# A change to a kernel

A Trainium2 kernel in raw Bass. Each change is traced through the code before it is run; then its result is given, and at the end why.

## The inputs

From the reference program:

~~~python
kernel_name = 'mk_conv_preact_d4_conv_nchw64_r2_ab813c'
~~~

The reference program's inputs, by name, type and shape:

~~~text
x: float32 [16, 32, 32, 32]
L0_conv_codebooks: float32 [8, 512, 32]
L1_conv_w_hidden: float32 [192, 32]
L1_conv_b_hidden: float32 [192]
L1_conv_w_dw: float32 [192, 3, 3]
L1_conv_b_dw: float32 [192]
L1_conv_w_proj: float32 [32, 64]
L1_conv_b_proj: float32 [32]
L1_conv_ln_w: float32 [64]
L1_conv_ln_b: float32 [64]
L2_conv_w_ud: float32 [32, 32, 9]
L2_conv_b_ud: float32 [32]
L2_conv_w_du: float32 [32, 32, 9]
L2_conv_b_du: float32 [32]
L2_conv_w_lr: float32 [32, 32, 9]
L2_conv_b_lr: float32 [32]
L2_conv_w_rl: float32 [32, 32, 9]
L2_conv_b_rl: float32 [32]
L3_conv_w_off: float32 [18, 32, 3, 3]
L3_conv_b_off: float32 [18]
L3_conv_g_gn_off: float32 [18]
L3_conv_b_gn_off: float32 [18]
L3_conv_w_dsc: float32 [32, 32, 9, 1]
L3_conv_b_dsc: float32 [32]
L3_conv_g_gn: float32 [32]
L3_conv_b_gn: float32 [32]
~~~

## The kernel

This version passes the check below. Parts that the changes do not touch are left out, as marked.

~~~python
from contextlib import ExitStack
import concourse.bass as bass
from concourse import mybir
F32 = mybir.dt.float32
BF16 = mybir.dt.bfloat16
F16 = mybir.dt.float16
U32 = mybir.dt.uint32
ALU = mybir.AluOpType
ACT = mybir.ActivationFunctionType
AX_X = mybir.AxisListType.X
P = 128
B, C, H, W = 16, 32, 32, 32
G = P // C
J = B // G
HW = H * W
BANK = 512
EPS = 1e-5
START = 1
NC, K = 8, 512
HALF = HW // 2
PAIRED = K // 2
CHUNKS = PAIRED // P
TT = HALF // P
TILES = TT * G
# ... lines 25 to 35 stand in the diff
FAR = ("pool", "act", "act", "act")
KEPT = 4
DRAIN = 5
LOWEST = -3.0e38
def prime(nc, semaphores):
    with nc.Block() as block:
        @block.sync
        def _(sp):
            for s in semaphores:
                sp.sem_inc(s, START)
def block_l0(nc, ps, X, io, const):
    ident16, iota, eps = const["ident16"], const["iota"], const["eps"]
    minus_iota, one, block_ones = const["minus_iota"], const["one"], const["block_ones"]
    with ExitStack() as ctx:
# ... lines 50 to 55 left out
        res = t("res", [P, UNITS, HALF])
# ... lines 57 to 63 left out
        csq = t("csq", [P, K], BF16)
        pick_csq = t("pick_csq", [P, NC, P])
        stage_row = t("stage_row", [P, NC, P], BF16)
        ct = t("ct", [P, NC - 1, K])
        ct_slot = t("ct_slot", [P, 2, K])
        row_slot = t("row_slot", [P, 2, P], BF16)
        cb = t("cb", [P, NC, 2, CHUNKS, C])
        cb_left = t("cb_left", [P, NC, 2, CHUNKS, C])
        cbp = t("cbp", [P, NC, 2, PARTS, CHUNKS, C], BF16)
        cbp_slot = t("cbp_slot", [P, 2, 2, PARTS, CHUNKS, C], BF16)
        gain = t("gain", [P, 2 * WIDE, PAIRED])
        scored = t("scored", [P, 3 * WIDE, PAIRED])
        top = t("top", [P, 2, TILES])
        idx8 = t("idx8", [P, 2, TILES, 8], U32)
        idx16 = t("idx16", [P, 2, TILES], F16)
        ib16 = t("ib16", [P, 2, G, HALF], F16)
# ... lines 80 to 82 left out
        product = t("product", [P, 2, HALF])
        signed = t("signed", [P, HALF])
# ... lines 85 to 93 left out
        s_csq = sem("csq")
# ... lines 95 to 102 left out
        s_res = sem("res")
        s_kept = sem("kept")
        s_score = sem("score")
        s_gain = sem("gain")
        s_top = sem("top")
        s_found = sem("found")
        s_idx = sem("idx")
        s_ibp = sem("ibp")
        s_ib = sem("ib")
# ... lines 112 to 116 left out
        s_middle = sem("middle_picked")
        s_off = sem("off_middle")
        s_product = sem("product")
        s_side = sem("side")
        s_sign = sem("sign")
        s_signed = sem("signed")
        s_out = sem("out")
        s_alone = sem("alone")
        FARS = {e: [g for g in range(G) if FAR[g] == e] for e in sorted(set(FAR))}
        def back(w, i, par, n):
            v = w - n
# ... lines 128 to 144 stand in the diff
        def _(sp):
            def load_x(j):
                for g in range(G):
                    sp.dma_start(X[C * g:C * g + C, j * HW:(j + 1) * HW],
                                 io["x"][J * g + j].rearrange("c h w -> c (h w)")).then_inc(s_x[j], 16)
            for a in range(G):
                sp.dma_start(squares[C * a:C * a + C],
                             io["codes_t"][2 * a:2 * a + 2].rearrange("s c k -> c s k")).then_inc(s_codes, 16)
            load_x(0)
            for g in range(G):
                sp.dma_start(ct_slot[C * g:C * g + C, 0, :], io["codes_t"][0]).then_inc(s_ct0, 16)
# ... lines 156 to 168 left out
            for s in range(1, NC):
                if s >= 2:
                    sp.wait_ge(s_score, START + (s - 1) * (UNITS * TILES))
                sp.dma_start(ct_slot[:, s % 2, :], ct[:, s - 1, :]).then_inc(s_slot[s % 2], 16)
                sp.dma_start(row_slot[:, s % 2, :], stage_row[:, s, :]).then_inc(s_slot[s % 2], 16)
                if s >= 2:
                    sp.wait_ge(s_middle, START + (s - 1) * UNITS)
                    load_picks(s)
            for par in range(2):
                sp.wait_ge(s_pick_slot[par], START + 16 * (NC // 2))
            sp.wait_ge(s_slot[0], START + 32 * (NC // 2 - 1))
            sp.wait_ge(s_slot[1], START + 32 * (NC // 2))
        @block.tensor
        def _(pe):
            pe.wait_ge(s_square, START + 2)
            pe.wait_ge(s_first, START + 16 * (1 + len(FIRST_CONSTS)))
            for a in range(2):
                mm = pe.matmul(ps[:, 0, :], csq_w[:, a, :], squares[:, a, :], start=(a == 0), stop=(a == 1))
            mm.then_inc(s_csqp, 1)
            pe.wait_ge(s_csq, START + 5)
            pe.wait_ge(s_row, START + 18)
# ... lines 190 to 212 stand in the diff
                    pe.wait_ge(s_in, ready)
                if g == 0:
                    pe.wait_ge(s_idx, START + v + 1)
                if g or not isinstance(v, int) or v > 0:
                    pe.wait_ge(s_ib, START + v * G + g)
                for tt in range(TT):
                    n = G * tt + g
                    mm = pe.matmul(ps[:, SPREAD, P * tt:P * (tt + 1)],
                                   idx16[:, i % 2, n:n + 1].to_broadcast([P, P]), ident16[:],
                                   start=True, stop=True)
                mm.then_inc(s_ibp, 1)
            def pick(i, par, kind, c):
                for a in range(PARTS):
                    for g in range(G):
                        mm = pe.matmul(ps[C * g:C * g + C, PICK, :],
                                       cbp_slot[:, par, kind, a, c, :],
# ... lines 229 to 258 stand in the diff
                        v, vi, vp = mid
                        pe.wait_ge(s_step, START + v + 1)
                        pick(vi, vp, 1, 0)
# ... lines 262 to 276 stand in the diff
            act.dma_start(csq_w[:], io["csq_w"]).then_inc(s_first, 16)
            for name in FIRST_CONSTS:
                act.dma_start(const[name][:], io[name]).then_inc(s_first, 16)
            act.dma_start(pick_csq[:], io["stage_row"]).then_inc(s_row, 16)
            act.dma_start(cb[:].rearrange("p s h a c -> p (s h a c)"),
                          io["codes"].rearrange("p s k c -> p (s k c)")).then_inc(s_cb, 16)
            for name in CONSTS:
                if name not in FIRST_CONSTS:
                    act.dma_start(const[name][:], io[name]).then_inc(s_in, 16)
            act.wait_ge(s_codes, START + 16 * G)
            nc.scalar.activation(squares[:], squares[:], ACT.Square).then_inc(s_square, 1)
            act.wait_ge(s_row, START + 16)
            nc.scalar.copy(row_slot[:, 0, :], pick_csq[:, 0, :]).then_inc(s_row, 1)
            nc.scalar.copy(stage_row[:], pick_csq[:]).then_inc(s_row, 1)
            act.wait_ge(s_first, START + 16 * (1 + len(FIRST_CONSTS)))
            def deviation(n, js):
                act.wait_ge(s_gn[n], START + 3 * len(js))
                nc.scalar.activation(std[:, js.start:js.stop], mv[:, js.start:js.stop, 1], ACT.Sqrt,
                                     bias=eps[:]).then_inc(s_std, 1)
            deviation(0, range(1))
            def distance(v, i, n):
                g = FARS["act"][n]
                nc.scalar.activation(away[:, n, :], ib16[:, i % 2, g, :], ACT.Abs,
                                     bias=minus_iota[:, 1:2]).then_inc(s_away, 1)
            def far(v, i, n):
# ... lines 302 to 318 stand in the diff
                        if not isinstance(v, int) or v >= KEPT:
                            act.wait_ge(s_signed, START + v - (KEPT - 1))
                        nc.scalar.copy(step[:, vi % KEPT, :], ps[:, PICK, :]).then_inc(s_step, 1)
                    if k == 1 and early:
# ... lines 323 to 339 stand in the diff
                            far(v, vi, k // 2)
                        else:
                            distance(v, vi, k // 2)
            periods(act, period, DRAIN)
        @block.gpsimd
        def _(pool):
            pool.wait_ge(s_cb, START + 16)
            nc.gpsimd.tensor_tensor(cb_left[:, :, 0], cb[:, :, 1], cb[:, :, 0], ALU.subtract).then_inc(s_cbp, 1)
            nc.gpsimd.tensor_tensor(cb_left[:, :, 1], cb[:, :, 0], cb[:, :, 1], ALU.add).then_inc(s_cbp, 1)
            pool.wait_ge(s_cbp, START + 2)
# ... lines 350 to 365 left out
            pool.wait_ge(s_in, START + 16 * (len(CONSTS) - len(FIRST_CONSTS)))
            for i in range(UNITS):
                pool.wait_ge(s_res, START + i + 1)
                xi = X[:, i * HALF:(i + 1) * HALF]
                nc.gpsimd.tensor_tensor(xi, xi, res[:, i, :], ALU.add).then_inc(s_kept, 1)
            pool.wait_ge(s_ct, START + 16 * G)
            nc.gpsimd.tensor_tensor(ct[:, :, PAIRED:], ct[:, :, PAIRED:], ct[:, :, :PAIRED],
                                    ALU.subtract).then_inc(s_diff, 1)
            def near(v, i, g):
                pool.wait_ge(s_ib, START + v * G + (g + 1))
# ... lines 376 to 393 stand in the diff
                                            ALU.subtract).then_inc(s_res, 1)
                if fresh:
                    v, vi, vp = fresh
                    near(v, vi, 3)
                    for g in FARS["pool"]:
                        nc.gpsimd.tensor_scalar(onehot[:, vi % 2, g, 1, :], ib16[:, vi % 2, g, :], iota[:, 1:2],
                                                None, ALU.is_equal).then_inc(s_far["pool"], 1)
                if early:
                    v, vi, vp = early
                    if not isinstance(v, int) or v >= 2:
                        pool.wait_ge(s_middle, START + v - 1)
                        pool.sem_inc(s_alone, 1)
                    near(v, vi, 0)
                if mid:
                    v, vi, vp = mid
                    pool.wait_ge(s_off, START + v + 1)
                    pool.sem_inc(s_alone, 1)
                    nc.gpsimd.tensor_tensor(product[:, vi % 2, :], res[:, vi, :], step[:, vi % KEPT, :],
                                            ALU.mult).then_inc(s_product, 1)
                if early:
                    near(early[0], early[1], 1)
            periods(pool, period, DRAIN)
        @block.vector
        def _(dve):
            dve.wait_ge(s_ct0, START + 16 * G)
            nc.vector.tensor_tensor(ct_slot[:, 0, PAIRED:], ct_slot[:, 0, PAIRED:], ct_slot[:, 0, :PAIRED],
                                    ALU.subtract).then_inc(s_diff0, 1)
            dve.wait_ge(s_square, START + 1)
            nc.vector.tensor_tensor(squares[:, :, PAIRED:], squares[:, :, PAIRED:], squares[:, :, :PAIRED],
                                    ALU.subtract).then_inc(s_square, 1)
            def measure(n, j):
                dve.wait_ge(s_x[j], START + 16 * G)
                for h in range(2):
                    at = j * HW + h * HALF
                    nc.vector.bn_stats(stats[:, j, h, :], X[:, at:at + HALF]).then_inc(s_gn[n], 1)
# ... lines 429 to 436 left out
            def normalise(j):
                for h in range(2):
                    at = j * HW + h * HALF
                    nc.vector.tensor_scalar(res[:, 2 * j + h, :], X[:, at:at + HALF], mv[:, j, 0:1],
                                            rstd[:, j:j + 1], ALU.subtract, ALU.mult).then_inc(s_res, 1)
# ... lines 442 to 456 left out
            nc.vector.tensor_copy(csq[:], ps[:, 0, :]).then_inc(s_csq, 1)
            dve.wait_ge(s_csq, START + 1)
            dve.wait_ge(s_first, START + 16 * (1 + len(FIRST_CONSTS)))
            nc.vector.scalar_tensor_tensor(out=csq_left[:], in0=csq[:], scalar=const["part_mask"][:, 0:1],
                                           in1=ps[:, 0, :], op0=ALU.mult, op1=ALU.add).then_inc(s_csq, 1)
            dve.wait_ge(s_csq, START + 2)
            nc.vector.tensor_copy(csq[:], csq_left[:]).then_inc(s_csq, 1)
            invert(0, first)
            normalise(0)
            dve.wait_ge(s_csq, START + 3)
            nc.vector.scalar_tensor_tensor(out=csq_left[:], in0=csq[:], scalar=const["part_mask"][:, 1:2],
# ... lines 468 to 506 stand in the diff
                xi = X[:, i * HALF:(i + 1) * HALF]
                nc.vector.tensor_tensor(xi, xi, res[:, i, :], ALU.subtract).then_inc(s_out, 1)
            dve.wait_ge(s_out, START + UNITS)
PATCH = 8
PAIRS = H // PATCH
TOKT = HW // P
HID = 6 * C
QC = 2 * C
PADW = W + 2
TAPROWS = 3 * C + 4
PIX = PATCH * PATCH
PRODS = 4 + 4 * (PIX - 4) // 2
def block_l1(nc, ps, X, io, const):
    ident, eps = const["ident"], const["eps"]
    with ExitStack() as ctx:
# ... lines 522 to 581 left out
        s_alone = sem("alone")
        LN_STEPS = 7
        ACT_TAPS = 9 - G
        def lay_tap(copy, n, j):
# ... lines 586 to 588 left out
            return copy(xt[:, kx, ky, :].rearrange("p (a b r c) -> p a b r c", a=PAIRS, b=PAIRS, r=PATCH), src)
# ... lines 590 to 592 left out
        def _(sp):
# ... lines 594 to 600 left out
            def gather(j, after):
                sp.wait_ge(s_xta, START + j * ACT_TAPS + ACT_TAPS)
                sp.sem_inc(s_alone, 1)
                sp.wait_ge(s_xtd, START + j * (9 - ACT_TAPS) + (9 - ACT_TAPS))
                sp.sem_inc(s_alone, 1)
# ... lines 606 to 617 left out
        def _(pe):
            pe.wait_ge(s_wc, START + 1)
            pe.wait_ge(s_in, START + 16 * (9 + G))
            def conv(g, j, pairs):
                if pairs[0] == 0:
                    pe.wait_ge(s_xi[g], START + j * (16 * 3) + 16 * 3)
                for py in pairs:
# ... lines 625 to 628 left out
                    for u in range(2):
                        for ky in range(3):
                            at = P * (2 * py + u)
                            mm = pe.matmul(ps[:, py % 2, HID * u:HID * (u + 1)],
                                           xi[:, ky, g, at:at + P], wc[:, ky, :],
                                           start=(ky == 0), stop=(ky == 2))
                    mm.then_inc(s_conv, 1)
            def dft(g, j, first):
# ... lines 637 to 641 left out
                for m, at in ((fa, 0), (fb, QC)):
                    for h in range(2):
                        rows = slice(PIX * h, PIX * (h + 1))
                        pe.matmul(ps[0:PRODS, 2 + 2 * h + (at > 0), :], m[rows, :],
                                  qkv[rows, g, :, at:at + QC], start=True, stop=True).then_inc(s_dft, 1)
# ... lines 647 to 660 left out
            def project(g, j):
                pe.wait_ge(s_yt, START + j * G + (g + 1))
                pe.sem_inc(s_alone, 1)
                if g == 0:
                    pe.wait_ge(s_biased, START + j * 2)
                    pe.sem_inc(s_alone, 1)
                for u in range(2):
                    rows = slice(QC * u, QC * (u + 1))
                    mm = pe.matmul(ps[C * g:C * g + C, 6 + u, :], wp[rows, :], yt[rows, :],
# ... lines 670 to 693 left out
        def _(act):
            for i, js in enumerate((range(1), range(1, J))):
                act.wait_ge(s_gn[i], START + 3 * len(js))
                nc.scalar.activation(std[:, js.start:js.stop], mv[:, js.start:js.stop, 1], ACT.Sqrt,
                                     bias=eps[:]).then_inc(s_std, 1)
                if i == 0:
                    act.wait_ge(s_xn, START + 1)
                    for n in range(ACT_TAPS):
                        lay_tap(nc.scalar.copy, n, 0).then_inc(s_xta, 1)
            act.wait_ge(s_xn, START + J)
            def copy_qkv(g, j, pairs):
                for py in pairs:
                    act.wait_ge(s_conv, START + j * (G * PAIRS) + (g * PAIRS + py + 1))
                    act.wait_ge(s_pool, START + j * (3 * G) + 3 * (g + 1))
                    nc.scalar.copy(qkv[:, g, 2 * py:2 * py + 2, :].rearrange("p t c -> p (t c)"),
                                   ps[:, py % 2, 0:2 * HID]).then_inc(s_qkv, 1)
            def copy_yt(g, j):
                act.wait_ge(s_tr, START + j * G + (g + 1))
                act.wait_ge(s_proj, START + j * G + g)
                nc.scalar.copy(yt[:], ps[:, 5, :]).then_inc(s_yt, 1)
            def add_bias(j):
                act.wait_ge(s_proj, START + j * G + G)
                act.wait_ge(s_out, START + j * PAIRS)
                for u in range(2):
                    nc.scalar.activation(biased[:, u, :], ps[:, 6 + u, :], ACT.Identity,
                                         bias=bp[:]).then_inc(s_biased, 1)
            def quarter(j, prev, last):
                for g in range(G):
                    ahead = (g + 1, j) if g + 1 < G else None if last else (0, j + 1)
                    behind = (g - 1, j) if g else None if prev is None else (G - 1, prev)
                    for h in range(2):
                        act.wait_ge(s_dft, START + j * (4 * G) + (4 * g + h + 1))
                        act.wait_ge(s_prod, START + j * (2 * G) + (max(0, 2 * g - 1 + h) if g else 0))
                        nc.scalar.copy(qf[:, h, :], ps[0:PRODS, 2 + 2 * h, :]).then_inc(s_qf, 1)
# ... lines 728 to 734 left out
                    nc.scalar.activation(pstd[:], vsum[:], ACT.Sqrt, bias=eps[:],
                                         scale=1.0 / QC).then_inc(s_pstd, 1)
# ... lines 737 to 740 left out
                    if not last:
# ... lines 742 to 744 left out
                        for n in range(3 * g, min(3 * g + 3, ACT_TAPS)):
                            lay_tap(nc.scalar.copy, n, j + 1).then_inc(s_xta, 1)
# ... lines 747 to 754 left out
        def _(pool):
            nc.gpsimd.memset(xpad[:, 0], 0.0).then_inc(s_border, 1)
            nc.gpsimd.memset(xpad[:, 1:], 0.0).then_inc(s_border, 1)
            pool.sem_inc(s_pool, 3 * G)
            pool.wait_ge(s_in, START + 16 * (9 + G))
            with pool.Fori(0, J) as j:
                for g in range(G):
# ... lines 762 to 765 left out
                    nc.gpsimd.tensor_tensor(y[1][:], y[0][:], lnw[:, None, :].to_broadcast([P, TOKT, QC]),
# ... lines 767 to 771 left out
        def _(dve):
            for i, js in enumerate((range(1), range(1, J))):
                for j in js:
                    for h in range(2):
                        at = j * HW + h * HALF
                        nc.vector.bn_stats(stats[:, j, h, :], X[:, at:at + HALF]).then_inc(s_gn[i], 1)
# ... lines 778 to 789 left out
                if i == 0:
# ... lines 791 to 794 left out
                    nc.vector.tensor_tensor(wc[:], wd[:], wh[:, None, :].to_broadcast([TAPROWS, 3, HID]),
                                            ALU.mult).then_inc(s_wc, 1)
            dve.wait_ge(s_xn, START + J)
            def add_output(j):
                xj = X[:, bass.ds(j * HW, HW)].rearrange("p (a r b c) -> p b a r c", r=PATCH, b=PAIRS, c=PATCH)
                for u in range(2):
                    dve.wait_ge(s_biased, START + j * 2 + (u + 1))
                    src = biased[:, u, :].rearrange("p (a x r c) -> p x a r c", x=2, r=PATCH, c=PATCH)
                    for x in range(2):
                        nc.vector.tensor_tensor(xj[:, 2 * u + x], xj[:, 2 * u + x], src[:, x],
                                                ALU.add).then_inc(s_out, 1)
            def quarter(j, prev, last):
                for g in range(G):
# ... lines 808 to 815 left out
                    nc.vector.tensor_reduce(msum[:], patches, AX_X, ALU.add).then_inc(s_ln, 1)
# ... lines 817 to 819 left out
                    nc.vector.tensor_tensor(cen[:], patches, mean[:, :, None].to_broadcast([P, TOKT, QC]),
                                            ALU.subtract).then_inc(s_ln, 1)
                    dve.wait_ge(s_pool, START + j * (3 * G) + (3 * G) + (3 * g + 1))
                    nc.vector.tensor_reduce(vsum[:], sq[:], AX_X, ALU.add).then_inc(s_ln, 1)
# ... lines 824 to 831 left out
                    nc.vector.tensor_tensor(y[0][:], cen[:], prstd[:, :, None].to_broadcast([P, TOKT, QC]),
                                            ALU.mult).then_inc(s_ln, 1)
                    dve.wait_ge(s_pool, START + j * (3 * G) + (3 * G) + (3 * g + 2))
                    nc.vector.tensor_tensor(y[2][:], y[1][:], lnb[:, None, :].to_broadcast([P, TOKT, QC]),
                                            ALU.add).then_inc(s_ln, 1)
# ... lines 837 to 846 left out
BLK = W // G
ROW = BLK + 2
SHIFTS = (-1, 0, 1)
STEPS = H - 1
DIRS = 4
def block_l2(nc, ps, X, io, const):
    ident, eps = const["ident"], const["eps"]
    with ExitStack() as ctx:
# ... lines 855 to 865 left out
        rows = t("rows", [P, H, B, ROW])
        columns = t("columns", [P, W, B, ROW])
        wt = t("wt", [P, DIRS, len(SHIFTS), P])
        bias = t("bias", [P, DIRS])
# ... lines 870 to 879 left out
        def line(d, n, shift=0):
            seq = rows if d < 2 else columns
# ... lines 882 to 891 left out
        def bank(turn, n, half):
            z = ps[:, 2 * n + half, :]
            if turn == 0:
                b = J * n + 2 * half
                return z.rearrange("p (j y x) -> p j y x", j=2, y=H), \
                    rows[:, :, b:b + 2, 1:1 + BLK].rearrange("p y j x -> p j y x")
# ... lines 898 to 900 left out
        def leave(copy, e, turn, half, wait):
            wait(s_turned, START + 2 * turn + half + 1)
            for n in ((0, 1) if e == "dve" else (2, 3)):
                src, dst = bank(turn, n, half)
                copy(dst, src).then_inc(s_left[e], 1)
# ... lines 906 to 908 left out
        def _(sp):
            sp.dma_start(wt[:], io["l2_w"]).then_inc(s_in, 16)
            sp.dma_start(bias[:], io["l2_b"]).then_inc(s_in, 16)
            sp.wait_ge(s_in, START + 32)
        @block.gpsimd
        def _(pool):
            nc.gpsimd.memset(rows[:], 0.0).then_inc(s_border, 1)
            nc.gpsimd.memset(columns[:], 0.0).then_inc(s_border, 1)
        @block.tensor
        def _(pe):
# ... lines 919 to 932 left out
            def step(d, i, parity, n):
                z = ps[:, parity, 0:P].rearrange("p (b x) -> p b x", b=B)
                if isinstance(i, int):
# ... lines 936 to 938 left out
                for k, shift in enumerate(SHIFTS):
# ... lines 940 to 945 left out
            for half in range(2):
                for r in range(G):
                    for q in range(G):
                        at = 1 + BLK // 2 * half
                        mm = move(2 * q + half, q, r, rows[part(q), r::4, :, at:at + BLK // 2].rearrange("p y b x -> p x b y"))
# ... lines 951 to 963 left out
        def _(act):
            act.wait_ge(s_gn, START + 3 * J)
            nc.scalar.activation(std[:], mv[:, :, 1], ACT.Sqrt, bias=eps[:]).then_inc(s_std, 1)
            act.wait_ge(s_border, START + 2)
            for turn in range(2):
                for half in range(2):
                    leave(nc.scalar.copy, "act", turn, half, act.wait_ge)
        @block.vector
        def _(dve):
            dve.sem_inc(s_line, 1)
            for j in range(J):
                for h in range(2):
                    at = j * HW + h * HALF
                    nc.vector.bn_stats(stats[:, j, h, :], X[:, at:at + HALF]).then_inc(s_gn, 1)
# ... lines 978 to 989 left out
            def step(d, i, parity, n):
# ... lines 991 to 993 left out
                nc.vector.scalar_tensor_tensor(out=row, in0=z, scalar=bias[:, d:d + 1], in1=row,
                                               op0=ALU.add, op1=ALU.max).then_inc(s_line, 1)
# ... lines 996 to 1005 left out
            for half in range(2):
                dve.wait_ge(s_turned, START + 4 + half + 1)
                for r in range(G):
                    xj = X[:, HW * 2 * half:HW * (2 * half + 2)].rearrange("p (j y r x) -> p r j y x", j=2, r=G, x=W)
                    src = ps[:, 2 * r + half, :].rearrange("p (j y x) -> p j y x", j=2, x=W)
                    nc.vector.tensor_tensor(xj[:, r], xj[:, r], src, ALU.add).then_inc(s_out, 1)
            dve.wait_ge(s_out, START + 2 * G)
SNAKE = 9
MID = SNAKE // 2
# ... lines 1015 to 1019 left out
NI, NP = len(ITEMS), len(POINTS)
NT = 2 * NI
PASSES = 2 * J
ROWS = H // 2
TERMS, SUMS, RAMPS, CUMS = 6, 6, 3, 2
SIDE, CUM, RAMP, ACC = 0, 1, 3, 6
PARTIALS = 2 * C
FIRST_OF = [next(n for n, it in enumerate(ITEMS) if it[0] == k) for k in POINTS]
LAST_OF = [max(n for n, it in enumerate(ITEMS) if it[0] == k) for k in POINTS]
RAMP_OF = {}
for _n, (_k, _m) in enumerate(ITEMS):
# ... lines 1031 to 1033 left out
NR = len(RAMP_OF)
TERM_OF = {q: t for t, q in RAMP_OF.items()}
OWN = ((0, 1), (2, 3), (4, 5), (6, 7), (8,))
def block_l3(nc, ps, X, io, const, out):
    eps = const["eps"]
    with ExitStack() as ctx:
# ... lines 1040 to 1091 left out
        s_off = sem("off")
# ... lines 1093 to 1095 left out
        s_sum = sem("sum")
# ... lines 1097 to 1121 left out
        def _(pe):
# ... lines 1123 to 1136 left out
            def running_sum(p, c):
                j, h = divmod(p, 2)
                n = p * NP + c
                if c == 0:
                    if p == 0:
                        pe.wait_ge(s_ones, START + 1)
                    pe.wait_ge(s_off, START + j + 1)
                if n >= CUMS:
                    before, point = divmod(n - CUMS, NP)
                    pe.wait_ge(s_term, START + before * NT + 2 * FIRST_OF[point] + 2)
                    if LAST_OF[point] > FIRST_OF[point]:
                        pe.wait_ge(s_ramp, START + before * NR + RAMP_OF[2 * LAST_OF[point] + 1] + 1)
                pe.matmul(ps[:, CUM + n % CUMS, :], ones[:, c, :], parts[:, j % 2, HALF * h:HALF * (h + 1)],
                          start=True, stop=True).then_inc(s_cum, 1)
            def accumulate(operands, first, last):
                for q, (k, values) in enumerate(operands):
                    for r in range(2):
                        rows = slice(PARTIALS * r, PARTIALS * (r + 1))
                        mm = pe.matmul(grid(ps[PARTIALS * q:PARTIALS * (q + 1), ACC + r, :]), w_dsc[rows, k, rows],
                                       values(rows), start=first, stop=last, skip_group_check=True)
                return mm
            def terms(p, i):
# ... lines 1159 to 1161 left out
                operands = [(ITEMS[n][0], lambda rows, b=(p * NI + n) % SUMS: grid(isum[rows, b, :]))
                            for n in (2 * i, 2 * i + 1)]
                accumulate(operands, i == 0, i == NI // 2 - 1).then_inc(s_used, 1)
            def own_rows(p, o):
                j, h = divmod(p, 2)
                at = MID + ROWS * h
                accumulate([(k, lambda rows, k=k: xe[rows, j, at:at + ROWS, k:k + W]) for k in OWN[o]], False, False)
# ... lines 1169 to 1250 left out
        def _(act):
            for i, js in enumerate((range(1), range(1, J))):
                act.wait_ge(s_gn[i], START + 3 * len(js))
                nc.scalar.activation(std[:, js.start:js.stop], xmv[:, js.start:js.stop, 1], ACT.Sqrt,
                                     bias=eps[:]).then_inc(s_std, 1)
            act.wait_ge(s_in, START + 16 * LOADS3)
            nc.scalar.copy(ones[:], sums[:]).then_inc(s_ones, 1)
            def copy_raw(norm, j, h):
                if norm == 0:
                    act.wait_ge(s_conv, START + j * 2 + (h + 1))
                    if j and h == 0:
                        act.wait_ge(s_off, START + j)
# ... lines 1263 to 1266 left out
                nc.scalar.activation(raw[:, norm, HALF * h:HALF * (h + 1)], ps[:, SIDE, :], ACT.Identity,
                                     bias=cols[:, 3 * norm:3 * norm + 1]).then_inc(s_raw[norm], 1)
            def group_std(norm, j):
                act.wait_ge(s_gavg[norm], START + j * 2 + 2)
                nc.scalar.activation(gstat[:, norm, 2:3], ps[:, SIDE, 1:2], ACT.Sqrt,
                                     bias=eps[:]).then_inc(s_gstd[norm], 1)
            def offsets(j):
                act.wait_ge(s_gs[0], START + j * GS + GS)
                if j:
                    act.wait_ge(s_off, START + j)
                nc.scalar.activation(off[:], raw[:, 0, :], ACT.Tanh, bias=gstat[:, 0, 5:6],
                                     scale=gstat[:, 0, 4:5]).then_inc(s_rounded, 1)
                act.wait_ge(s_rounded, START + 3 * j + 1)
                nc.scalar.copy(rounded[:], off[:]).then_inc(s_rounded, 1)
            def middle_part(j):
                act.wait_ge(s_left, START + 2 * j + 1)
                nc.scalar.copy(rounded[:], left[:]).then_inc(s_rounded, 1)
            def all_parts(j):
# ... lines 1285 to 1287 left out
                nc.scalar.copy(parts[:, j % 2, :], off[:]).then_inc(s_off, 1)
            def output(j):
# ... lines 1290 to 1292 left out
                nc.scalar.activation(y[:], raw[:, 1, :], ACT.Relu, bias=gstat[:, 1, 5:6],
                                     scale=gstat[:, 1, 4:5]).then_inc(s_y, 1)
            def copy_partial(p):
# ... lines 1296 to 1298 left out
                for r in range(2):
                    nc.scalar.copy(partial[:, r, :], ps[:, ACC + r, :]).then_inc(s_partial, 1)
# ... lines 1301 to 1306 left out
            for p in range(PASSES):
                j, h = divmod(p, 2)
                for n, (k, m) in enumerate(ITEMS):
                    if m:
# ... lines 1311 to 1313 left out
                        for e, sign in enumerate((1.0, -1.0)):
                            q = p * NR + RAMP_OF[2 * n + e]
                            if q >= RAMPS:
                                before, of = divmod(q - RAMPS, NR)
                                act.wait_ge(s_term, START + before * NT + TERM_OF[of] + 1)
                            nc.scalar.activation(ps[:, RAMP + q % RAMPS, :], ps[:, CUM + (p * NP + c) % CUMS, :],
                                                 ACT.Relu, bias=minus[:, m:m + 1], scale=sign).then_inc(s_ramp, 1)
# ... lines 1321 to 1351 left out
        def _(pool):
# ... lines 1353 to 1379 left out
            for p in range(PASSES):
                j, h = divmod(p, 2)
                for n in range(NI):
# ... lines 1383 to 1387 left out
                    nc.gpsimd.tensor_tensor(isum[:, it % SUMS, :], term[:, t0, :], term[:, t0 + 1, :],
                                            ALU.add).then_inc(s_sum, 1)
                    if j + 1 < J and n == 3:
                        slope(j + 1) if h == 0 else bow(j + 1)
                    if h == 1 and j and n == 19:
                        pool.wait_ge(s_y, START + j)
                        xj = X[:, (j - 1) * HW:j * HW]
                        nc.gpsimd.tensor_tensor(xj, xj, y[:], ALU.add).then_inc(s_out, 1)
        @block.vector
        def _(dve):
            for i, js in enumerate((range(1), range(1, J))):
                for j in js:
                    for h in range(2):
                        at = j * HW + h * HALF
                        nc.vector.bn_stats(xstats[:, j, h, :], X[:, at:at + HALF]).then_inc(s_gn[i], 1)
# ... lines 1403 to 1409 left out
                for j in js:
                    for dst, done in ((xz[:, j, 1:H + 1, 1:W + 1], s_xz), (xe[:, j, MID:MID + H, MID:MID + W], s_xe)):
                        nc.vector.tensor_scalar(dst, grid(X[:, j * HW:(j + 1) * HW]), xmv[:, j, 0:1],
                                                rstd[:, j:j + 1], ALU.subtract, ALU.mult).then_inc(done, 1)
# ... lines 1414 to 1420 left out
            def spread_of(norm, j):
# ... lines 1422 to 1425 left out
                nc.vector.tensor_scalar(g[:, 0:1], mv[:, norm, 0:1], g[:, 7:8], None, ALU.add).then_inc(s_gs[norm], 1)
                dve.wait_ge(s_gs[norm], START + j * GS + 5)
                nc.vector.tensor_scalar(g[:, 1:2], g[:, 0:1], g[:, 0:1], mv[:, norm, 1:2],
                                        ALU.mult, ALU.add).then_inc(s_gs[norm], 1)
            def gain_of(norm, j):
# ... lines 1431 to 1437 left out
                nc.vector.tensor_scalar(g[:, 5:6], g[:, 4:5], g[:, 7:8], cols[:, 3 * norm + 2:3 * norm + 3],
                                        ALU.mult, ALU.add).then_inc(s_gs[norm], 1)
            def first_left(j):
                dve.wait_ge(s_rounded, START + 3 * j + 2)
                nc.vector.scalar_tensor_tensor(out=left[:], in0=rounded[:], scalar=part_mask[:, 0:1], in1=off[:],
                                               op0=ALU.mult, op1=ALU.add).then_inc(s_left, 1)
# ... lines 1444 to 1453 left out
            for p in range(PASSES):
                j, h = divmod(p, 2)
                for n, (k, m) in enumerate(ITEMS):
# ... lines 1457 to 1461 left out
                    for e in range(2):
# ... lines 1463 to 1470 left out
                        if m == 0:
                            at = MID - e + ROWS * h
# ... lines 1473 to 1476 left out
                        else:
                            at = MID + (-m if e else m) - 1 + ROWS * h
# ... lines 1479 to 1513 left out
CONSTS = ["ident", "ident16", "iota", "eps", "minus_iota", "one", "block_ones", "part_mask", "minus_tiny"]
# ... lines 1515 to 1533 left out
def lay_out(inputs, np):
# ... lines 1535 to 1606 left out
    at = np.arange(P)
# ... lines 1608 to 1613 left out
def build_program(nc, io, out):
    with ExitStack() as ctx:
# ... lines 1616 to 1618 left out
        ps = ctx.enter_context(nc.psum_tensor("ps", [P, 8, BANK], F32))
        const = {name: t("c_" + name, list(io[name].shape), io[name].dtype) for name in CONSTS}
# ... lines 1621 to 1624 left out
def kernel(**inputs):
# ... lines 1626 to 1630 left out
    io = {n: nc.dram_tensor("in_" + n, a.shape, mybir.dt.from_np(a.dtype), kind="ExternalInput").ap()
# ... lines 1632 to 1636 left out
~~~

## The check

Each version is built for the chip and then run in the instruction-level simulator with its race detector on. The run must end, and the outputs must be finite and agree with the reference within bounds. A version can fail by a data race, a semaphore race, a deadlock, NaN or inf, wrong values, a read of memory that it has not written, or a refusal by the build. The simulator fills memory that was never written with NaN and refuses most reads of bytes that still belong to an earlier tile.

## Change 1, to the kernel above

~~~diff
--- before.py
+++ after.py
@@ -25,11 +25,12 @@
 UNITS = 2 * J
 ALL = UNITS * NC
 PARTS = 3
-GROUPS = (3, 3, 3, 3, 2, 2)
-SLOTS = len(GROUPS)
-FIRST = [sum(GROUPS[:k]) for k in range(SLOTS)]
-END = [sum(GROUPS[:k + 1]) for k in range(SLOTS)]
-WIDE = max(GROUPS)
+WIDE = 3
+STAGE_TILES = UNITS * TILES
+GROUPS = -(-STAGE_TILES // WIDE)
+END = [min(WIDE * (g + 1), STAGE_TILES) for g in range(GROUPS)]
+OWNED = [[g for g in range(GROUPS) if WIDE * g // TILES == i] for i in range(UNITS)]
+SLOTS = max(len(o) for o in OWNED)
 MISC = 2 * WIDE
 SPREAD, PICK = MISC, MISC + 1
 FIRST_CONSTS = ("part_mask", "eps")
@@ -128,17 +129,27 @@
             if isinstance(v, int) and not 0 <= v < ALL:
                 return None
             return v, (i - n) % UNITS, par if i >= n else 1 - par
+        def slot(w, i, k):
+            if k >= len(OWNED[i]):
+                return None
+            g = OWNED[i][k]
+            return g, (w - i) * TILES, range(WIDE * g, END[g])
+        def opening(w, i):
+            return isinstance(w, int) and w == i
+        def before(tiles, g, n):
+            return tiles + (END[g - n] if g >= n else END[g - n] - STAGE_TILES)
         def periods(eng, period, drain):
             for i in range(UNITS):
-                period(i, i, True, 0, None)
+                period(i, i, True, 0, None, 0)
             with eng.Fori(0, (NC - 2) // 2) as q:
                 for u in range(2):
                     for i in range(UNITS):
-                        period(q * (2 * UNITS) + (UNITS * (1 + u) + i), i, True, 1 - u, q + 1)
+                        period(q * (2 * UNITS) + (UNITS * (1 + u) + i), i, True, 1 - u, q + 1,
+                               q * (2 * GROUPS) + GROUPS * (1 + u))
             for i in range(UNITS):
-                period(ALL - UNITS + i, i, True, 1, NC // 2)
+                period(ALL - UNITS + i, i, True, 1, NC // 2, GROUPS * (NC - 1))
             for i in range(drain):
-                period(ALL + i, i, False, 0, None)
+                period(ALL + i, i, False, 0, None, None)
         prime(nc, semaphores)
         block = ctx.enter_context(nc.Block())
         @block.sync
@@ -190,23 +201,22 @@
             pe.wait_ge(s_diff0, START + 1)
             ready = START + 16 * (len(CONSTS) - len(FIRST_CONSTS))
             def scores(w, i, par, k):
-                at = WIDE * (k % 2)
+                g, tiles, group = slot(w, i, k)
+                at = WIDE * ((g + par) % 2)
                 if k == 0:
                     pe.wait_ge(s_res, START + w + 1)
-                if k >= 2:
-                    pe.wait_ge(s_top, START + w * TILES + END[k - 2])
-                elif not isinstance(w, int) or w > 0:
-                    pe.wait_ge(s_top, START + w * TILES + (END[k + SLOTS - 2] - TILES))
-                for n in range(FIRST[k], END[k]):
+                if group[-1] // TILES > i:
+                    pe.wait_ge(s_res, START + w + 2)
+                if g >= 2 or not opening(w, i):
+                    pe.wait_ge(s_top, START + before(tiles, g, 2))
+                for m, n in enumerate(group):
                     rows = slice(C * (n % G), C * (n % G) + C)
-                    pe.matmul(ps[:, at + n - FIRST[k], :],
-                              row_slot[rows, par, :], csq[rows, :],
+                    pe.matmul(ps[:, at + m, :], row_slot[rows, par, :], csq[rows, :],
                               start=True, stop=False, skip_group_check=True)
-                for n in range(FIRST[k], END[k]):
+                for m, n in enumerate(group):
                     rows = slice(C * (n % G), C * (n % G) + C)
-                    tt = n // G
-                    pe.matmul(ps[:, at + n - FIRST[k], :], res[rows, i, P * tt:P * (tt + 1)],
-                              ct_slot[rows, par, :],
+                    tt = n % TILES // G
+                    pe.matmul(ps[:, at + m, :], res[rows, n // TILES, P * tt:P * (tt + 1)], ct_slot[rows, par, :],
                               start=False, stop=True, skip_group_check=True).then_inc(s_score, 1)
             def spread(v, i, g):
                 if isinstance(v, int) and v == 0:
@@ -229,30 +239,42 @@
                                        onehot[:, i % 2, g, c, :], start=(c == 0 and a == 0), stop=True,
                                        skip_group_check=True)
                 return mm
-            def period(w, i, scoring, par, use):
-                early, mid, late = (back(w, i, par, n) for n in (1, 3, 4))
+            def side(v, i, fresh):
+                pe.wait_ge(s_product, START + v + 1)
+                if fresh:
+                    pe.wait_ge(s_ib, START + fresh[0] * G + (G - 1))
+                else:
+                    pe.wait_ge(s_ib, START + ALL * G)
+                pe.matmul(ps[:, SPREAD, :], block_ones[:], product[:, i % 2, :],
+                          start=True, stop=True).then_inc(s_side, 1)
+            def period(w, i, scoring, par, use, groups):
+                early, fresh, mid, done = (back(w, i, par, n) for n in (1, 2, 3, 5))
                 if i == 0 and use is not None:
                     pe.wait_ge(s_slot[par], START + use * 32)
                 for k in range(SLOTS):
-                    if scoring:
+                    if scoring and slot(w, i, k):
                         scores(w, i, par, k)
+                    if k == 0 and done:
+                        side(done[0], done[1], fresh)
                     if k == 0 and mid:
                         v, vi, vp = mid
                         pe.wait_ge(s_near, START + v * G + G)
                         if vi == 0:
                             pe.wait_ge(s_pick_slot[vp], START + (16 if use is None else (use + (1 - vp)) * 16))
                         if not isinstance(v, int) or v > 0:
-                            if late:
-                                pe.wait_ge(s_off, START + v)
-                            if not isinstance(v, int) or v > 1:
-                                pe.wait_ge(s_sign, START + v - 1)
+                            pe.wait_ge(s_off, START + v)
                         pick(vi, vp, 0, 0)
+                    if k == 1 and fresh:
+                        v, vi, vp = fresh
+                        if done:
+                            pe.wait_ge(s_sign, START + done[0] + 1)
+                        spread(v, vi, G - 1)
                     if k == 1 and mid:
                         v, vi, vp = mid
                         for e in FARS:
                             pe.wait_ge(s_far[e], START + v * len(FARS[e]) + len(FARS[e]))
                         pick(vi, vp, 0, 1).then_inc(s_steps, 1)
-                    if k >= 2 and early:
+                    if 2 <= k < 2 + G - 1 and early:
                         v, vi, vp = early
                         spread(v, vi, k - 2)
                     if k == 2 and mid:
@@ -262,15 +284,6 @@
                     if k == 3 and mid:
                         v, vi, vp = mid
                         pick(vi, vp, 1, 1).then_inc(s_middle, 1)
-                    if k == 5 and late:
-                        v, vi, vp = late
-                        pe.wait_ge(s_product, START + v + 1)
-                        if mid:
-                            pe.wait_ge(s_off, START + mid[0] + 1)
-                        else:
-                            pe.wait_ge(s_sign, START + v)
-                        pe.matmul(ps[:, PICK, :], block_ones[:], product[:, vi % 2, :],
-                                  start=True, stop=True).then_inc(s_side, 1)
             periods(pe, period, DRAIN)
         @block.scalar
         def _(act):
@@ -302,17 +315,30 @@
                 act.wait_ge(s_away, START + v * len(FARS["act"]) + (n + 1))
                 nc.scalar.activation(onehot[:, i % 2, FARS["act"][n], 1, :], away[:, n, :], ACT.Relu,
                                      bias=one[:], scale=-1.0).then_inc(s_far["act"], 1)
-            def period(w, i, scoring, par, use):
-                early, fresh, mid, late = (back(w, i, par, n) for n in (1, 2, 3, 4))
+            def copy_spread(v, i, g):
+                act.wait_ge(s_ibp, START + v * G + (g + 1))
+                nc.scalar.copy(ib16[:, i % 2, g, :], ps[:, SPREAD, :]).then_inc(s_ib, 1)
+            def period(w, i, scoring, par, use, groups):
+                early, fresh, mid, done = (back(w, i, par, n) for n in (1, 2, 3, 5))
                 for k in range(SLOTS):
-                    if scoring:
-                        at = WIDE * (k % 2)
-                        act.wait_ge(s_score, START + w * TILES + END[k])
-                        nc.scalar.activation(gain[:, at:at + GROUPS[k], :], ps[:, at:at + GROUPS[k], PAIRED:],
+                    if scoring and slot(w, i, k):
+                        g, tiles, group = slot(w, i, k)
+                        at = WIDE * ((g + par) % 2)
+                        act.wait_ge(s_score, START + tiles + END[g])
+                        nc.scalar.activation(gain[:, at:at + len(group), :], ps[:, at:at + len(group), PAIRED:],
                                              ACT.Relu).then_inc(s_gain, 1)
                     if isinstance(w, int) and w == 0 and k == 3:
                         deviation(1, range(1, J))
                         act.wait_ge(s_in, START + 16 * (len(CONSTS) - len(FIRST_CONSTS)))
+                    if k == 0 and done:
+                        v, vi, vp = done
+                        act.wait_ge(s_side, START + v + 1)
+                        if not isinstance(v, int) or v >= 1:
+                            act.wait_ge(s_res, START + v + UNITS)
+                        nc.scalar.activation(signed[:], ps[:, SPREAD, :], ACT.Sign,
+                                             bias=const["minus_tiny"][:]).then_inc(s_sign, 1)
+                    if k == 1 and fresh:
+                        copy_spread(fresh[0], fresh[1], G - 1)
                     if k == 1 and mid:
                         v, vi, vp = mid
                         act.wait_ge(s_steps, START + v + 1)
@@ -323,17 +349,8 @@
                         v, vi, vp = early
                         act.wait_ge(s_found, START + v * TILES + TILES)
                         nc.scalar.copy(idx16[:, vi % 2, :], idx8[:, vi % 2, :, 0]).then_inc(s_idx, 1)
-                    if k >= 2 and early:
-                        v, vi, vp = early
-                        act.wait_ge(s_ibp, START + v * G + (k - 1))
-                        nc.scalar.copy(ib16[:, vi % 2, k - 2, :], ps[:, SPREAD, :]).then_inc(s_ib, 1)
-                    if k == 5 and late:
-                        v, vi, vp = late
-                        act.wait_ge(s_side, START + v + 1)
-                        if not isinstance(v, int) or v >= 1:
-                            act.wait_ge(s_res, START + v + UNITS)
-                        nc.scalar.activation(signed[:], ps[:, PICK, :], ACT.Sign,
-                                             bias=const["minus_tiny"][:]).then_inc(s_sign, 1)
+                    if 2 <= k < 2 + G - 1 and early:
+                        copy_spread(early[0], early[1], k - 2)
                     if fresh:
                         v, vi, vp = fresh
                         if k % 2:
@@ -376,18 +393,16 @@
                 pool.sem_inc(s_alone, 1)
                 nc.gpsimd.tensor_scalar(onehot[:, i % 2, g, 0, :], ib16[:, i % 2, g, :], iota[:, 0:1], None,
                                         ALU.is_equal).then_inc(s_near, 1)
-            def period(w, i, scoring, par, use):
+            def period(w, i, scoring, par, use, groups):
                 early, fresh, mid, done = (back(w, i, par, n) for n in (1, 2, 3, 5))
+                if fresh:
+                    near(fresh[0], fresh[1], 2)
                 if done:
                     v, vi, vp = done
                     pool.wait_ge(s_sign, START + v + 1)
                     pool.sem_inc(s_alone, 1)
                     nc.gpsimd.tensor_tensor(signed[:], signed[:], step[:, vi % KEPT, :],
                                             ALU.mult).then_inc(s_signed, 1)
-                if fresh:
-                    near(fresh[0], fresh[1], 2)
-                if done:
-                    v, vi, vp = done
                     pool.wait_ge(s_signed, START + v + 1)
                     pool.sem_inc(s_alone, 1)
                     nc.gpsimd.tensor_tensor(res[:, vi, :], res[:, vi, :], signed[:],
@@ -468,39 +483,52 @@
                                            in1=csq_left[:], op0=ALU.mult, op1=ALU.add).then_inc(s_csq, 1)
             dve.wait_ge(s_csq, START + 4)
             nc.vector.tensor_copy(csq[:], csq_left[:]).then_inc(s_csq, 1)
-            def find(i, k):
-                for n in range(FIRST[k], END[k]):
-                    nc.vector.max_index(idx8[:, i % 2, n, :], top[:, i % 2, n:n + 1].to_broadcast([P, 8]),
-                                        scored[:, WIDE * (k % 3) + n - FIRST[k], :]).then_inc(s_found, 1)
-            def period(w, i, scoring, par, use):
+            def scored_at(g, par):
+                return WIDE * ((g + GROUPS * par) % 3)
+            def find(g, par):
+                for m, n in enumerate(range(WIDE * g, END[g])):
+                    u = n // TILES % 2
+                    nc.vector.max_index(idx8[:, u, n % TILES, :],
+                                        top[:, u, n % TILES:n % TILES + 1].to_broadcast([P, 8]),
+                                        scored[:, scored_at(g, par) + m, :]).then_inc(s_found, 1)
+            def add_middle(mid):
+                v, vi, vp = mid
+                dve.wait_ge(s_middle, START + v + 1)
+                nc.vector.tensor_tensor(res[:, vi, :], res[:, vi, :], ps[:, PICK, :],
+                                        ALU.add).then_inc(s_off, 1)
+            def period(w, i, scoring, par, use, groups):
                 early, mid = (back(w, i, par, n) for n in (1, 3))
                 for k in range(SLOTS):
-                    if k == 0 and early:
-                        dve.wait_ge(s_top, START + early[0] * TILES + TILES)
+                    if scoring and slot(w, i, k):
+                        g, tiles, group = slot(w, i, k)
+                        at = WIDE * ((g + par) % 2)
+                        if g or not opening(w, i):
+                            dve.wait_ge(s_top, START + before(tiles, g, 1))
+                            dve.sem_inc(s_alone, 1)
+                        if g < 2 and par == 0 and not opening(w, i):
+                            dve.wait_ge(s_found, START + before(tiles, g, 2))
+                            dve.sem_inc(s_alone, 1)
+                        dve.wait_ge(s_gain, START + groups + (g + 1))
                         dve.sem_inc(s_alone, 1)
-                    if k and scoring:
-                        dve.wait_ge(s_top, START + w * TILES + END[k - 1])
+                        for m, n in enumerate(group):
+                            nc.vector.tensor_tensor_reduce(
+                                out=scored[:, scored_at(g, par) + m, :], in0=ps[:, at + m, :PAIRED],
+                                in1=gain[:, at + m, :], scale=1.0, scalar=LOWEST, op0=ALU.add, op1=ALU.max,
+                                accum_out=top[:, n // TILES % 2, n % TILES:n % TILES + 1]).then_inc(s_top, 1)
+                        if k == 3 and mid:
+                            add_middle(mid)
+                        if g:
+                            find(g - 1, par)
+                        elif not opening(w, i):
+                            find(GROUPS - 1, 1 - par)
+                    if k == 0 and not scoring and i == 0:
+                        dve.wait_ge(s_top, START + ALL * TILES)
                         dve.sem_inc(s_alone, 1)
-                    if scoring:
-                        dve.wait_ge(s_gain, START + w * SLOTS + (k + 1))
-                        dve.sem_inc(s_alone, 1)
-                        for n in range(FIRST[k], END[k]):
-                            m = n - FIRST[k]
-                            nc.vector.tensor_tensor_reduce(
-                                out=scored[:, WIDE * (k % 3) + m, :], in0=ps[:, WIDE * (k % 2) + m, :PAIRED],
-                                in1=gain[:, WIDE * (k % 2) + m, :], scale=1.0, scalar=LOWEST, op0=ALU.add,
-                                op1=ALU.max, accum_out=top[:, i % 2, n:n + 1]).then_inc(s_top, 1)
-                    if k == 0 and early:
-                        find(early[1], SLOTS - 1)
-                    if k and scoring:
-                        find(i, k - 1)
+                        find(GROUPS - 1, 1)
                     if isinstance(w, int) and w < 2:
                         late_quarters(w, k)
-                    if k == 3 and mid:
-                        v, vi, vp = mid
-                        dve.wait_ge(s_middle, START + v + 1)
-                        nc.vector.tensor_tensor(res[:, vi, :], res[:, vi, :], ps[:, PICK, :],
-                                                ALU.add).then_inc(s_off, 1)
+                    if k == 3 and mid and not scoring:
+                        add_middle(mid)
             periods(dve, period, DRAIN)
             for i in range(UNITS):
                 dve.wait_ge(s_res, START + ALL + i + 1)
~~~

### Trace

1. Hunks in order.
 - Constants: `GROUPS` becomes a count, `OWNED` and `STAGE_TILES` are new, `SLOTS = max(...)`. These feed PSUM banks 0–5, `gain` and `scored`.
 - `slot`, `opening`, `before`, and a `groups` argument for `period`.
 - PE `scores`: banks `WIDE * ((g + par) % 2)`, waits on `s_res`, `s_top`.
 - PE `period`: `side` moves from bank `PICK` (7) to `SPREAD` (6) at k=0 of the period five behind; the g=3 spread moves to the period two behind; waits on `s_off`, `s_sign`, `s_ib` are rewritten.
 - ACT: gain per group, Sign at k=0 from `SPREAD`, `copy_spread`.
 - Pool: `near(fresh, 2)` goes before the sign multiply.
 - DVE: `find`, `scored_at`, `add_middle`, reduction by stage-wide group.

2. Constants. C=32, G=4, J=4, UNITS=8, HALF=512, TILES=16, STAGE_TILES=128. GROUPS = ceil(128/3) = 43, and END[42]=128, so the last group holds two tiles. OWNED: unit 0 has 0–5, unit 1 has 6–10, 2 has 11–15, 3 has 16–21, 4 has 22–26, 5 has 27–31, 6 has 32–37, 7 has 38–42. Lengths 6,5,5,6,5,5,6,5; SLOTS=6. Every unit has at least 5 groups, so k==3 always scores in scoring periods and `add_middle` runs once in each that has `mid`.

3. Do banks alternate across a stage seam? 43 is odd, so group 42 of par 0 uses half 0 and group 0 of par 1 uses half (0+1)%2=1. Back from par 1, group 42 uses half 1 and group 0 half 0. `before(tiles, 0, 2)` uses END[41]-128 = -2 and `before(tiles, 1, 2)` uses 0, so PE waits exactly for the reductions two groups back. Each reduction has itself waited on `s_gain`, which covers the ACT read and `gain` reuse.

4. Does `scored` rotate safely? Par 1 is shifted by 43%3=1. From par 0: group 42 in slot 0, next slot 1; fine. From par 1: 41 in slot 0, 42 in slot 1, then group 0 of par 0 in slot 0 again, two groups back. The line `if g < 2 and par == 0 and not opening(w, i)` waits on `s_found` for exactly those two finds. Elsewhere the distance is at least three, and the wait on `s_top` of the previous group follows the older find on this FIFO queue.

5. Counts. `s_gain` is one per group: base 0, then q*86+43*(1+u), then 301; 43 per stage matches. `s_top` and `s_found` remain one per tile. At period ALL the DVE issues `find(GROUPS - 1, 1)`, completing the last unit.

6. Spanning groups. Group 5 reads `res` of unit 1 and waits for `START + w + 2`; `normalise(0)` supplies units 0 and 1. Group 10 in period 1, k=4 needs unit 2, from `late_quarters`, whose body is left out; no deadlock can be claimed from it. In later stages unit w+1 is refreshed by Pool in period w-2, so the wait is satisfiable. `top` and `idx8` use the tile's own unit parity. The `idx16` copy reads the older `idx8` before ACT's later gains of that period, which DVE awaits before the spanning find.

7. Bank PICK. `pick` kind 0 now waits `s_off` of the previous unit, so DVE has read the middle; kind 1 waits `s_step`, so ACT has copied the step. Removing the sign wait there is sound, since `side` no longer uses this bank.

8. Bank SPREAD, middle trip. In period w PE writes side(w-5), spread(w-2, 3), then spread(w-1, 0..2). `side` waits `s_ib` at `fresh[0] * G + 3`, the copy that last read the bank. `spread(fresh, 3)` waits `s_sign` for done+1. Every later spread waits `s_ib` for the preceding copy. Steady state closes, and so do first trips: with `done` absent there is no sign to await.

9. Can the steady state hang? Sign(v) waits side(v) and `s_res` of v-1, which Pool gives in the previous period. The product for side(v) was made in period w-2. Pool's `near(fresh, 2)` needs a copy from the previous period. No cycle appears.

10. Bank SPREAD in the drain: what separates side(v) from Sign(v-1) when `fresh` is None? Here ALL=64, with drain periods 64–68. Fresh is w-2, so it is None from period 66. Mid is w-3, None from 67. The branch then waits only `s_product` at v+1 and `pe.wait_ge(s_ib, START + ALL * G)`.
 - Period 66: side(61), then mid=63 runs; PE waits `s_step` at START+64 before kind 1. ACT issues that step copy at k=1 after Sign(61) at k=0, and ACT is a strict FIFO by the Trainium skill's TensorE page. So side(62) in period 67 follows Sign(61).
 - Period 67: side(62). Early, fresh and mid are all None, scoring is False; PE executes nothing else.
 - Period 68: side(63). It waits `s_product` ≥ START+64 and `s_ib` ≥ START+256.

11. Does product(63) imply Sign(62)? Pool makes product(63) in period 66 as mid. Earlier in that period it waits `s_sign` for done=61, not 62; Sign(62) is awaited by Pool only in period 67. DVE's `s_off` for 63 rests on `s_middle`, unrelated to Sign(62). `s_ib` reached 256 in period 65. Thus no printed wait orders side(63) after Sign(62).

12. What did the old lines have? When mid was None, `pe.wait_ge(s_sign, START + v)`, which is Sign(v-1). The replacement branch has only `s_ib`. The two accesses: PE writes `ps[:, SPREAD, :]`, all 128 partitions of bank 6; ACT reads the same bank in `nc.scalar.activation(signed[:], ps[:, SPREAD, :], ACT.Sign`.

13. Could timing hide it? Sign(62) also waits `s_res` at START+62+8, the subtract of unit 61, which Pool issues in period 66 just before product(63). Sign(62) and side(63) therefore both wait on the same Pool queue, with no edge between them. The Trainium skill's PSUM page says a TensorE write against a ScalarE read of one bank and quadrant is not arbitrated and raises a collision. If side(63) lands first, unit 62 also takes the wrong sign.

14. Remaining places: `signed` is single, guarded by Sign's `s_res` wait; Pool's multiply and subtract keep their waits. Product slots alternate, and product(v) follows Sign(v-2), hence side(v-2). In period 65, distance for g=3 at k=4 follows far(1)'s wait on a later ACT result than the copy.

15. Weighing. Steady state, group arithmetic and rotations hold. The one fault is certain on every schedule as a missing edge: side(63) against Sign(62) in bank 6 in the last drain period. Wrong values would be its consequence on some schedules; the unordered bank access is met first. The forecast is a data race.

Verdict before the run: it fails with a data race (chance of passing: 5 in 100).

### Result

The version failed with a data race.

~~~text
PsumBankConflict: PSUM bank conflict (core 0): PE WRITE(ps) and the earlier Activation READ(ps) both use PSUM bank 6, partitions 0-31, and nothing orders them: the earlier instruction is Activation instruction #1192 and engine PE is only synchronized with Activation instructions through #1191.
Prior Instruction I-6188 : ACT Activation wait:S[l0_res]>=71 out=[dt.float32@l0_signed_set:[[512, 128], [1, 512]]] in=[dt.float32@ps_set+3072:[[4096, 128], [1, 512]], dt.float32@c_minus_tiny_set:[[1, 128], [1, 1]], 1, 0] func=ActivationFunctionType.Sign  update:S[l0_sign]++1
Current Instruction I-4442 :  PE Matmult wait:S[l0_ib]>=257 out=[dt.float32@ps_set+3072:[[4096, 128], [1, 512]]] in=[dt.float32@l0_product_set+512:[[1024, 128], [1, 512]], dt.float32@c_block_ones_set:[[128, 128], [1, 128]]] start_tensor_calc=True stop_tensor_calc=True tile_size=(128, 128) tile_position=(0, 0)  update:S[l0_side]++1
~~~

## Trying a fix

Steps 10 to 12 found this. `l0_res>=71` is START+62+8, so Activation #1192 is Sign(62). `l0_ib>=257` with `l0_product_set+512` is side(63). Both use PSUM bank 6. The `else` branch of `side` must again wait for Sign(v-1), as the removed line did.

~~~diff
--- before.py
+++ after.py
@@ -246,4 +246,5 @@
                 else:
                     pe.wait_ge(s_ib, START + ALL * G)
+                    pe.wait_ge(s_sign, START + v)
                 pe.matmul(ps[:, SPREAD, :], block_ones[:], product[:, i % 2, :],
                           start=True, stop=True).then_inc(s_side, 1)
~~~

The wait puts side(61), side(62) and side(63) each behind the previous Sign. The threshold START + v counts Sign(0) to Sign(v-1), and Sign(v) itself waits for side(v), so no uncounted increment can race. No cycle appears: Sign(62) needs side(62) and Pool's subtract of unit 61, neither of which needs side(63). The fault lay in the last drain period, so little of this block remains to hide another. Chance of passing: 90 in 100.

The patched version passed the check.

The run confirms the added `s_sign` wait under the simulator; the patched version was not run on a chip. It cures the fault, because PE now has an edge from the ACT read before it writes bank 6 again. For side(61) and side(62) the line repeats an order that other waits already gave. No part of the change is given up, and no overlap that was safe. The printed code shows no second place to mend.

## Why change 1 failed

The deciding rule is the PSUM page's of the Trainium skill: a TensorE write and a ScalarE read of one bank and quadrant must be ordered. The page says the hardware does not arbitrate and colliding reads mostly return wrong data, so a chip is exposed too. Whether the two overlap in time there was not run.

Before the change, the matmul used bank `PICK`, and its else branch held `pe.wait_ge(s_sign, START + v)`, which protected the last read.

The trace in hindsight. The forecast was right, and by the true cause. Steps 10 and 11 decided it: the period-68 trip, and the count showing that product(63) follows Sign(61) only.

Step 6 met left-out lines in `late_quarters` and claimed no deadlock from them. The patched version settles its doubt about group 10 under the simulator, along with the stage seams of steps 3 and 4 and the cycle question of step 9. No second fault was named.

To carry over. When a matmul moves to another PSUM bank and its waits are rewritten, run each drain period by hand and check that, in the branch where the usual neighbour is None, the write is still ordered after the bank's last reader, by a wait there or by an earlier one.
